# Earlier issue of the prologue's weight loads, folds and splits in a hand-synchronised cross-attention and spectral-FFN kernel

A Trainium2 kernel in raw Bass, reviewed for correctness before it was run.

## The reference

~~~python
import numpy as np
import jax
import jax.numpy as jnp
def _softmax(x, axis=-1):
    return jax.nn.softmax(x, axis=axis)
def _gelu(x):
    return jax.nn.gelu(x, approximate=True)
def _silu(x):
    return jax.nn.silu(x)
def _sigmoid(x):
    return jax.nn.sigmoid(x)
def _layernorm(x, axis=-1, eps=1e-05):
    m = jnp.mean(x, axis=axis, keepdims=True)
    v = jnp.var(x, axis=axis, keepdims=True)
    return (x - m) / jnp.sqrt(v + eps)
def _scatter_add(tgt, idx, src, axis=0):
    return tgt.at[idx].add(src)
def _segment_sum(src, seg, n):
    return jax.ops.segment_sum(src, seg, n)
kernel_name = 'mk_xattn_ffn_d1_seqx_r2_6088c4'
def setup_inputs(seed: int=0):
    np.random.seed(seed)
    _w = jnp.asarray
    def _rec_inputs():
        import jax
        import jax.numpy as jnp
        _rk = jax.random.key(seed)
        x = -0.0002928 + 1 * jax.random.normal(jax.random.fold_in(_rk, 1), (2, 2048, 512), jnp.float32)
        _lenS = 2048 - jax.random.randint(jax.random.fold_in(_rk, 7), (2,), 0, max(1, 2048 // 4) + 1, jnp.int32)
        _lenS2 = 128 - jax.random.randint(jax.random.fold_in(_rk, 8), (2,), 0, max(1, 128 // 4) + 1, jnp.int32)
        _ctx_1024P = jax.random.normal(jax.random.fold_in(_rk, 11), (2, 16, 512), jnp.float32)
        _ctx_1024c = jax.random.dirichlet(jax.random.fold_in(_rk, 511), 0.3 * jnp.ones((16,), jnp.float32), (2, 128))
        _ctx_1024t = jnp.einsum('bsk,bkd->bsd', _ctx_1024c, _ctx_1024P)
        _ctx_1024t = _ctx_1024t * jax.lax.rsqrt(jnp.mean(jnp.square(_ctx_1024t)) + 1e-12) * 0.953939
        ctx_1024 = -1.39393e-06 + 0.999914 * (_ctx_1024t + 0.3 * jax.random.normal(jax.random.fold_in(_rk, 611), (2, 128, 512), jnp.float32))
        _validS = jnp.arange(2048)[None, :] < _lenS[:, None]
        _validS2 = jnp.arange(128)[None, :] < _lenS2[:, None]
        _causal = jnp.tril(jnp.ones((2048, 2048), dtype=bool))
        mask_Bx1xSxS2_fk0 = jnp.where(jnp.broadcast_to(_validS2[:, None, None, :], (2, 1, 2048, 128)), 0.0, 1.0).astype(jnp.float32)
        return (x, ctx_1024, mask_Bx1xSxS2_fk0)
    x, ctx_1024, mask_Bx1xSxS2_fk0 = _rec_inputs()
    def _L0_xattn_setup():
        import jax, jax.numpy as jnp
        import numpy as np
        MODEL_SIZE = 512
        H = 16
        KEY_SIZE = MODEL_SIZE // H
        key = jax.random.key(seed)
        ks = jax.random.split(key, 12)
        B, Q, K, D = (2, 1024, 1024, MODEL_SIZE)
        s = 1.0 / np.sqrt(D)
        inp = {'decoder_output': jax.random.normal(ks[0], (B, Q, D), jnp.float32), 'encoder_output': jax.random.normal(ks[1], (B, K, D), jnp.float32), 'mask': jax.random.randint(ks[2], (B, 1, Q, K), 0, 2).astype(jnp.float32), 'wq_w': jax.random.normal(ks[3], (D, D), jnp.float32) * s, 'wq_b': jnp.zeros((D,), jnp.float32), 'wk_w': jax.random.normal(ks[4], (D, D), jnp.float32) * s, 'wk_b': jnp.zeros((D,), jnp.float32), 'wv_w': jax.random.normal(ks[5], (D, D), jnp.float32) * s, 'wv_b': jnp.zeros((D,), jnp.float32), 'wo_w': jax.random.normal(ks[6], (D, D), jnp.float32) * s, 'wo_b': jnp.zeros((D,), jnp.float32)}
        return inp
    _L0_xattn_all = _L0_xattn_setup()
    _L0_xattn_in = {k: v for k, v in _L0_xattn_all.items() if k in ('wq_w', 'wq_b', 'wk_w', 'wk_b', 'wv_w', 'wv_b', 'wo_w', 'wo_b')}
    del _L0_xattn_all
    def _L0_ffn_setup():
        import jax, jax.numpy as jnp
        import numpy as np
        B, N, D = (4, 1024, 512)
        SPARSITY = 0.01
        key = jax.random.key(seed)
        k1, k2, k3 = jax.random.split(key, 3)
        x = jax.random.normal(k1, (B, N, D), dtype=jnp.float32)
        spatial = jax.random.normal(k2, (D, D), dtype=jnp.float32) * 0.02
        freq = jnp.fft.fft(spatial, axis=-1)
        k = int(D * SPARSITY)
        mag = jnp.abs(freq)
        kth = jax.lax.top_k(mag, k)[0][:, -1:]
        w_sparse = jnp.where(mag >= kth, freq, 0.0 + 0j)
        bias = jax.random.normal(k3, (D,), dtype=jnp.float32) * 0.01
        return {'x': x, 'w_freq_real': jnp.real(w_sparse).astype(jnp.float32), 'w_freq_imag': jnp.imag(w_sparse).astype(jnp.float32), 'bias': bias}
    _L0_ffn_all = _L0_ffn_setup()
    _L0_ffn_in = {k: v for k, v in _L0_ffn_all.items() if k in ('w_freq_real', 'w_freq_imag', 'bias')}
    del _L0_ffn_all
    return {'x': x, 'ctx_1024': ctx_1024, 'mask_Bx1xSxS2_fk0': mask_Bx1xSxS2_fk0, 'L0_xattn_wq_w': _L0_xattn_in['wq_w'], 'L0_xattn_wq_b': _L0_xattn_in['wq_b'], 'L0_xattn_wk_w': _L0_xattn_in['wk_w'], 'L0_xattn_wk_b': _L0_xattn_in['wk_b'], 'L0_xattn_wv_w': _L0_xattn_in['wv_w'], 'L0_xattn_wv_b': _L0_xattn_in['wv_b'], 'L0_xattn_wo_w': _L0_xattn_in['wo_w'], 'L0_xattn_wo_b': _L0_xattn_in['wo_b'], 'L0_ffn_w_freq_real': _L0_ffn_in['w_freq_real'], 'L0_ffn_w_freq_imag': _L0_ffn_in['w_freq_imag'], 'L0_ffn_bias': _L0_ffn_in['bias']}
def reference(x, ctx_1024, mask_Bx1xSxS2_fk0, L0_xattn_wq_w, L0_xattn_wq_b, L0_xattn_wk_w, L0_xattn_wk_b, L0_xattn_wv_w, L0_xattn_wv_b, L0_xattn_wo_w, L0_xattn_wo_b, L0_ffn_w_freq_real, L0_ffn_w_freq_imag, L0_ffn_bias):
    import jax
    import jax.numpy as jnp
    def _L0_xattn_ref(decoder_output, encoder_output, mask, wq_w, wq_b, wk_w, wk_b, wv_w, wv_b, wo_w, wo_b):
        import jax, jax.numpy as jnp
        import numpy as np
        MODEL_SIZE = 512
        H = 16
        KEY_SIZE = MODEL_SIZE // H
        B, Qs, D = decoder_output.shape
        Ks = encoder_output.shape[1]
        q = decoder_output @ wq_w + wq_b
        k = encoder_output @ wk_w + wk_b
        v = encoder_output @ wv_w + wv_b
        q = q.reshape(B, Qs, H, KEY_SIZE).transpose(0, 2, 1, 3)
        k = k.reshape(B, Ks, H, KEY_SIZE).transpose(0, 2, 1, 3)
        v = v.reshape(B, Ks, H, KEY_SIZE).transpose(0, 2, 1, 3)
        score = jnp.einsum('bhqd,bhkd->bhqk', q, k) / jnp.sqrt(jnp.asarray(KEY_SIZE, (score_dtype := q.dtype)))
        score = score * mask
        score = jnp.where(score == 0, jnp.asarray(-1000000000.0, score_dtype), score)
        alignment = jax.nn.softmax(score, axis=-1)
        context = jnp.einsum('bhqk,bhkd->bhqd', alignment, v)
        context = context.transpose(0, 2, 1, 3).reshape(B, Qs, D)
        return context @ wo_w + wo_b
    def _L0_ffn_ref(x, w_freq_real, w_freq_imag, bias):
        import jax, jax.numpy as jnp
        import numpy as np
        B, N, D = (4, 1024, 512)
        SPARSITY = 0.01
        w = jax.lax.complex(w_freq_real, w_freq_imag)
        x_freq = jnp.fft.fft(x, axis=-1)
        y_freq = jnp.einsum('bnd,do->bno', x_freq, w)
        y = jnp.real(jnp.fft.ifft(y_freq, axis=-1))
        return y + bias
    x = x + _L0_xattn_ref(_layernorm(x, axis=-1), ctx_1024, mask_Bx1xSxS2_fk0, L0_xattn_wq_w, L0_xattn_wq_b, L0_xattn_wk_w, L0_xattn_wk_b, L0_xattn_wv_w, L0_xattn_wv_b, L0_xattn_wo_w, L0_xattn_wo_b)
    x = x + _L0_ffn_ref(_layernorm(x, axis=-1), L0_ffn_w_freq_real, L0_ffn_w_freq_imag, L0_ffn_bias)
    return x
_drawn_inputs = setup_inputs
def setup_inputs(seed=0):
    import zlib
    import numpy as np
    out = dict(_drawn_inputs(seed))
    spreads = {'L0_xattn_wq_b': (0.0, 0.439),
     'L0_xattn_wk_b': (0.0, 0.8),
     'L0_xattn_wv_b': (0.0, 0.1),
     'L0_xattn_wo_b': (0.0, 0.1)}
    factors = {'L0_ffn_bias': 8.0}
    for name, (base, spread) in spreads.items():
        noise = np.random.default_rng([zlib.crc32(name.encode()), seed]).standard_normal(out[name].shape)
        drawn = base * np.exp(spread * noise) if base else spread * noise
        out[name] = jnp.asarray(drawn.astype(out[name].dtype))
    for name, factor in factors.items():
        out[name] = (out[name] * factor).astype(out[name].dtype)
    return out
~~~

## The kernel before

This version passed the check below.

~~~python
from contextlib import ExitStack
import concourse.bass as bass
from concourse import mybir
ALU = mybir.AluOpType
ACT = mybir.ActivationFunctionType
AX = mybir.AxisListType
F32 = mybir.dt.float32
F32R = mybir.dt.float32r
F16 = mybir.dt.float16
D = 512
NB = 2
S = 2048
KEYS = 128
CH = 256
NC = NB * S // CH
NS = 4 * NC
V0, V1 = -13, NS + 15
NEG = 1e9
MASK_SCALE = 1e-9 / 32.0 ** 0.5
EPS = 1e-5
NX = 6
NM = 3
NZ = 3
NO = 4
def plan():
    fills, slots, held = [], {}, []
    early = {
        -10: [("CT", 0), ("CT", 1)],
        -9: [("K", 0)],
        -8: [("K", 1)],
        -4: [("V", 0)], -3: [("V", 1)],
        0: [("U", 0)], 1: [("U", 1)], 2: [("U", 2), ("U", 3)],
        3: [("M", 0)], 4: [("M", 1)], 5: [("M", 2)], 6: [("M", 3)],
    }
    for v in range(V0, V1):
        c, r = divmod(v, 4)
        g = {
            0: [("Q", c + 1, 1), ("WO", c - 2, 0), ("XT", c + 2, 0)],
            1: [("XT", c + 2, 1), ("WO", c - 2, 1)],
            2: [("T2", c - 2, 0), ("Q", c + 2, 0), ("FF", c - 3, 1)],
            3: [("T2", c - 2, 1), ("FF", c - 2, 0)],
        }[r]
        g = [f for f in g if 0 <= f[1] < NC] + early.get(v, [])
        base = len(fills)
        fills += g
        gs = [("G", base + i) for i in range(len(g))]
        if g and g[0][0] in ("U", "M"):
            gs = [None] + gs
        items = [i for i in gs[:1] if i]
        if 0 <= v - 2 < NS:
            items += [("PT", v - 2, 0), ("PT", v - 2, 1)]
        items += gs[1:2]
        if 0 <= v + 1 < NS:
            items += [("S", v + 1, 0), ("S", v + 1, 1)]
        if 0 <= v - 3 < NS:
            items += [("PV", v - 3)]
        items += gs[2:]
        here = [base + i for i in range(len(g))]
        late = here[-1:] if g and g[-1][0] in ("XT", "FF") else []
        here = here[:len(here) - len(late)]
        now = 0 if g and g[0][0] in ("U", "M") else 1
        slots[v] = (items, held, here[:now], here[now:])
        held = late
    return fills, slots
def stats_slot(c, t):
    return (-12, -7, -3)[c] if c < 3 else 4 * (c - 4) + 3 if t == 0 else 4 * (c - 3) + 2
def norm_slot(c):
    return (-9, -7, -2)[c] if c < 3 else 4 * (c - 3) + 3
def build(nc, x, ctx_in, mask, wq, bq, wk, bk, wv, bv, wo, bo, lparts, tables, bf, eye, out):
    fills, slots = plan()
    at = {f: n for n, f in enumerate(fills)}
    with ExitStack() as stack:
        def sem(name):
            return stack.enter_context(nc.semaphore(name))
        base = 16512
        top = nc.sbuf_usable_end
        stack.enter_context(nc.sbuf_tensor("arena", [128, (top - base) // 4 - 16], F32))
        pos = [base]
        def sb(name, shape, dt, where=None):
            n = 2 if dt == F16 else 4
            for s in shape[1:]:
                n *= s
            n = (n + 31) // 32 * 32
            a = pos[0] if where is None else where
            if where is None:
                pos[0] += n
            assert a + n <= top, (name, a + n, top)
            return nc.alloc_sbuf_tensor_at(name, shape, dt, offset=a), a
        xs, _ = sb("xs", [128, NX, 2, D], F32)
        xn, _ = sb("xn", [128, 2, D], F32)
        xth, _ = sb("xth", [128, 4, CH], F32R)
        xtl, _ = sb("xtl", [128, 4, CH], F32R)
        wqh, _ = sb("wqh", [128, 4, D], F32R)
        wql, _ = sb("wql", [128, 4, D], F32R)
        woh, _ = sb("woh", [128, 4, D], F32R)
        wol, _ = sb("wol", [128, 4, D], F32R)
        mh, _ = sb("mh", [128, 4, D], F32R)
        ml, _ = sb("ml", [128, 4, D], F32R)
        qh, _ = sb("qh", [128, 4, CH], F16)
        ql, _ = sb("ql", [128, 4, CH], F16)
        qs0, _ = sb("qs0", [128, 4, 4, CH], F16)
        qs1, a_qs1 = sb("qs1", [128, 4, 4, CH], F16)
        qs = [qs0, qs1]
        ks, _ = sb("ks", [128, 4, 4, NB, KEYS], F16)
        vs, _ = sb("vs", [128, NB, D], F32)
        ones, _ = sb("ones", [128, 128], F32)
        ident, _ = sb("ident", [128, 128], F32)
        ms, _ = sb("ms", [128, NM, 2, KEYS], F32)
        zs, a_zs = sb("zs", [128, NZ, 2, 4, KEYS], F32)
        pt, a_pt = sb("pt", [128, 2, 4, CH], F32)
        rec, _ = sb("rec", [128, 2, CH], F32)
        ch, a_ch = sb("ch", [128, 2, 4, CH], F32R)
        cl, _ = sb("cl", [128, 2, 4, CH], F32R)
        x1, _ = sb("x1", [128, NO, D], F32)
        x1n, _ = sb("x1n", [128, 2, D], F32)
        rzb, _ = sb("rzb", [128, 2, 8, 32], F32)
        cn, _ = sb("cn", [128, 2, CH], F32)
        x1h, a_x1h = sb("x1h", [128, 2, 4, 128], F32R)
        x1l, _ = sb("x1l", [128, 2, 4, 128], F32R)
        bob, _ = sb("bob", [128, D], F32)
        bfb, _ = sb("bfb", [128, D], F32)
        bqc, _ = sb("bqc", [128, 4], F32)
        bkc, _ = sb("bkc", [128, 4], F32)
        bvr, _ = sb("bvr", [1, D], F32)
        half, _ = sb("half", [128, 2], F32)
        st1, _ = sb("st1", [128, 2, 6], F32)
        ag1, _ = sb("ag1", [128, 2, 2, 2], F32)
        sm1, _ = sb("sm1", [128, 2, 3, 2], F32)
        st2, _ = sb("st2", [128, 2, 6], F32)
        ag2, _ = sb("ag2", [128, 2, 2], F32)
        sm2, _ = sb("sm2", [128, 2, 4], F32)
        nmin, _ = sb("nmin", [128, 4, 8], F32)
        nbias, _ = sb("nbias", [128, 4, 8], F32)
        zsum, _ = sb("zsum", [128, 4, 8], F32)
        rz, _ = sb("rz", [128, 4, 8], F32)
        us, a_us = sb("us", [128, 4, D], F32)
        wvs, a_wv = sb("wvs", [128, 4, D], F32)
        wks, _ = sb("wks", [128, 4, D], F32, a_zs)
        cxs, _ = sb("cxs", [128, NB, D], F32, a_zs + 8192)
        cxt, _ = sb("cxt", [128, NB, 4, KEYS], F32, a_pt)
        kh, _ = sb("kh", [128, 4, NB, KEYS], F16, a_qs1)
        kl, _ = sb("kl", [128, 4, NB, KEYS], F16, a_qs1 + 2048)
        lp, _ = sb("lp", [128, 16, 512], F32, a_ch)
        assert a_ch + 32768 == a_x1h
        tb, _ = sb("tb", [128, 4, D], F32, a_x1h)
        wqs, _ = sb("wqs", [128, 4, D], F32, a_us)
        wos, _ = sb("wos", [128, 4, D], F32, a_wv)
        bank = [stack.enter_context(nc.psum_tensor(f"bank{i}", [128, 512], F32)) for i in range(8)]
        A, PB, CX, G = bank[0:2], bank[2:4], bank[4], bank[5:8]
        d_x = [sem(f"d_x{i}") for i in range(NX)]
        d_m = [sem(f"d_m{i}") for i in range(NM)]
        d_q = [sem(f"d_q{i}") for i in range(2)]
        d_o = [sem(f"d_o{i}") for i in range(NO)]
        d_eye, d_cx, d_wk, d_wv, d_wo, d_bb = (sem(f"d_{n}") for n in ("eye", "cx", "wk", "wv", "wo", "bb"))
        d_wq = [sem(f"d_wq{i}") for i in range(2)]
        d_b, d_tb, d_ks = (sem(f"d_{n}") for n in ("b", "tb", "ks"))
        d_lp = [sem(f"d_lp{i}") for i in range(4)]
        g_done, sc_done, pt_done, pv_done = (sem(n) for n in ("g_done", "sc_done", "pt_done", "pv_done"))
        g_hi, ex_done, pt_copied, ch_done = (sem(n) for n in ("g_hi", "ex_done", "pt_copied", "ch_done"))
        w_hi, rc_done = sem("w_hi"), sem("rc_done")
        g_free, tt_done, eq_done, mn_done = (sem(n) for n in ("g_free", "tt_done", "eq_done", "mn_done"))
        rz_done, cn_done, s1_done, a1_done, s2_done, a2_done, w_lo = (
            sem(n) for n in ("rz_done", "cn_done", "s1_done", "a1_done", "s2_done", "a2_done", "w_lo"))
        p_const, p_ms, p_nb, p_cl, p_n1, p_xb, p_n2, p_x1b, p_sm, p_l, p_rz = (
            sem(n) for n in ("p_const", "p_ms", "p_nb", "p_cl", "p_n1", "p_xb", "p_n2", "p_x1b", "p_sm", "p_l", "p_rz"))
        hi_count = {}
        for n, f in enumerate(fills):
            if f[0] in ("XT", "Q", "T2", "M", "K"):
                hi_count[n] = len(hi_count) + 1
        def tile_of(c, t):
            return 2 * c + t
        x_d = x.rearrange("b (c t p) d -> p (b c) t d", t=2, p=128)
        m_d = mask.rearrange("b o (c t p) k -> p (b o c) t k", t=2, p=128)
        o_d = out.rearrange("b (n p) d -> p (b n) d", p=128)
        def w_view(w):
            return w.rearrange("(k p) n -> p k n", p=128)
        block = stack.enter_context(nc.Block())
        @block.sync
        def _(sp):
            def load_x(c):
                if c >= NX:
                    sp.wait_ge(g_free, at["WO", c - NX, 1] + 1)
                sp.dma_start(xs[:, c % NX], x_d[:, c]).then_inc(d_x[c % NX], 16)
            def load_mask(c):
                if c >= NM:
                    sp.wait_ge(tt_done, 2 * (4 * (c - NM) + 3) + 2)
                sp.dma_start(ms[:, c % NM], m_d[:, c]).then_inc(d_m[c % NM], 16)
            def stack_q(c):
                sp.wait_ge(g_free, at["Q", c, 1] + 1)
                if c == 1:
                    sp.wait_ge(d_ks, 12 * 16)
                if c >= 2:
                    sp.wait_ge(sc_done, 2 * (4 * (c - 2) + 3) + 2)
                for j in range(4):
                    for k, src in enumerate((qh, ql, qh)):
                        sp.dma_start(qs[c % 2][32 * k:32 * k + 32, :, j, :],
                                     src[32 * j:32 * j + 32, :, :]).then_inc(d_q[c % 2], 16)
            def store(c, t):
                n = tile_of(c, t)
                sp.wait_ge(g_free, at["FF", c, t] + 1)
                sp.dma_start(o_d[:, n], x1[:, n % NO, :]).then_inc(d_o[n % NO], 16)
            def load_parts(i):
                sp.dma_start(lp[:, 4 * i:4 * i + 4, :], lparts[:, 4 * i:4 * i + 4, :]).then_inc(d_lp[i], 16)
            sp.dma_start(cxs[:], ctx_in.rearrange("b k d -> k b d")).then_inc(d_cx, 16)
            sp.dma_start(ident[:], eye).then_inc(d_eye, 16)
            sp.dma_start(wks[:], w_view(wk)).then_inc(d_wk, 16)
            load_x(0)
            sp.dma_start(bqc[:], bq).then_inc(d_b, 16)
            sp.dma_start(bkc[:], bk).then_inc(d_b, 16)
            sp.dma_start(bvr[:], bv.rearrange("(o n) -> o n", o=1)).then_inc(d_b, 16)
            for i in range(2):
                sp.dma_start(wqs[:, 2 * i:2 * i + 2], w_view(wq)[:, 2 * i:2 * i + 2]).then_inc(d_wq[i], 16)
            load_x(1)
            sp.dma_start(bob[:], bo.rearrange("(o n) -> o n", o=1).broadcast_to([128, D])).then_inc(d_bb, 16)
            sp.dma_start(bfb[:], bf.rearrange("(o n) -> o n", o=1).broadcast_to([128, D])).then_inc(d_bb, 16)
            sp.dma_start(wvs[:], w_view(wv)).then_inc(d_wv, 16)
            load_mask(0)
            load_x(2)
            sp.wait_ge(g_free, at["K", 1] + 1)
            for j in range(4):
                for k, src in enumerate((kh, kh, kl)):
                    sp.dma_start(ks[32 * k:32 * k + 32, :, j, :, :].rearrange("p g b k -> p g (b k)"),
                                 src[32 * j:32 * j + 32].rearrange("p g b k -> p g (b k)")).then_inc(d_ks, 16)
            for i in range(2):
                load_parts(i)
            for v in range(V0, V1):
                c, r = divmod(v, 4)
                if r == 1 and 0 <= c + 1 < NC:
                    stack_q(c + 1)
                if v == -3:
                    sp.dma_start(tb[:], tables).then_inc(d_tb, 16)
                if v == 0:
                    sp.wait_ge(g_done, at["V", 1] + 1)
                    sp.dma_start(wos[:], w_view(wo)).then_inc(d_wo, 16)
                if r == 2 and 3 <= c + 4 < NC:
                    load_x(c + 4)
                if v == -2:
                    load_parts(2)
                    load_parts(3)
                if r == 0 and 1 <= c + 1 < NC:
                    load_mask(c + 1)
                if r == 0 and 0 <= c - 3 < NC:
                    store(c - 3, 0)
                if r == 3 and 0 <= c - 3 < NC:
                    store(c - 3, 1)
            for i in range(NO):
                sp.wait_ge(d_o[i], 16 * len(range(i, 2 * NC, NO)))
        @block.tensor
        def _(pe):
            def split_mm(o, pairs):
                mm = []
                for (h, l), (m, n) in pairs:
                    mm += [(h, m), (h, n), (l, m)]
                for i, (a, b) in enumerate(mm):
                    last = pe.matmul(o, a, b, start=(i == 0), stop=(i == len(mm) - 1))
                return last
            def full_mm(o, pairs):
                for i, (a, b) in enumerate(pairs):
                    last = pe.matmul(o, a, b, start=(i == 0), stop=(i == len(pairs) - 1))
                return last
            def fill(n):
                kind, c, *rest = fills[n]
                f = rest[0] if rest else 0
                o = G[n % 3]
                if n >= 3:
                    pe.wait_ge(g_free, n - 2)
                if kind == "CT":
                    if c == 0:
                        pe.wait_ge(d_eye, 16)
                        pe.wait_ge(d_cx, 16)
                    for k in range(4):
                        last = pe.transpose(o[:, 128 * k:128 * k + 128], cxs[:, c, 128 * k:128 * k + 128], ident[:])
                elif kind == "K":
                    pe.wait_ge(d_wk, 16)
                    pe.wait_ge(g_free, at["CT", 1] + 1)
                    for i in range(2):
                        g = 2 * c + i
                        last = full_mm(o[:, 256 * i:256 * i + 256],
                                       [(wks[:, k, 128 * g:128 * g + 128], cxt[:, :, k, :]) for k in range(4)])
                elif kind == "V":
                    pe.wait_ge(d_wv, 16)
                    pe.wait_ge(d_b, 3 * 16)
                    pe.wait_ge(p_const, 1)
                    last = full_mm(o[:], [(cxt[:, c, k, :], wvs[:, k, :]) for k in range(4)]
                                   + [(ones[0:1, :], bvr[:])])
                elif kind == "U":
                    pe.wait_ge(p_l, 6 if c < 2 else 12)
                    pe.wait_ge(d_tb, 16)
                    u, dt = divmod(c, 2)
                    pairs = []
                    for part in range(2):
                        for k in range(2):
                            lhs = lp[:, 4 * (2 * u + part), 256 * k + 128 * dt:256 * k + 128 * dt + 128]
                            pairs.append((lhs, tb[:, 2 * part + k, :]))
                    last = full_mm(o[:], pairs)
                elif kind == "M":
                    pe.wait_ge(g_free, at["U", 3] + 1)
                    last = full_mm(o[:], [(us[:, k, 128 * c:128 * c + 128], tb[:, k, :]) for k in range(4)])
                elif kind == "XT":
                    pe.wait_ge(p_n1, 2 * c + 2)
                    for i in range(2):
                        for t in range(2):
                            a = 256 * i + 128 * t
                            k = 2 * f + i
                            last = pe.transpose(o[:, a:a + 128], xn[:, t, 128 * k:128 * k + 128], ident[:])
                elif kind == "Q":
                    pe.wait_ge(w_lo, 2)
                    pe.wait_ge(g_free, at["XT", c, 1] + 1)
                    for i in range(2):
                        g = slice(128 * (2 * f + i), 128 * (2 * f + i) + 128)
                        last = split_mm(o[:, 256 * i:256 * i + 256],
                                        [((wqh[:, k, g], wql[:, k, g]), (xth[:, k, :], xtl[:, k, :]))
                                         for k in range(4)])
                elif kind == "WO":
                    pe.wait_ge(w_lo, 4)
                    pe.wait_ge(ch_done, 4 * c + 4)
                    pe.wait_ge(p_cl, 4 * c + 4)
                    g = slice(128 * f, 128 * f + 128)
                    last = split_mm(o[:], [((ch[:, c % 2, k, g], cl[:, c % 2, k, g]), (woh[:, k, :], wol[:, k, :]))
                                           for k in range(4)])
                elif kind == "T2":
                    pe.wait_ge(p_n2, tile_of(c, f) + 1)
                    for k in range(4):
                        last = pe.transpose(o[:, 128 * k:128 * k + 128], x1n[:, f, 128 * k:128 * k + 128], ident[:])
                elif kind == "FF":
                    pe.wait_ge(g_free, max(at["T2", c, f], at["M", 3]) + 1)
                    last = split_mm(o[:], [((x1h[:, f, k, :], x1l[:, f, k, :]), (mh[:, k, :], ml[:, k, :]))
                                           for k in range(4)])
                last.then_inc(g_done, 1)
            def scores(s, t):
                n = 2 * s + t
                c, g = divmod(s, 4)
                if s == 0:
                    pe.wait_ge(d_ks, 12 * 16)
                if g == 0:
                    pe.wait_ge(d_q[c % 2], 12 * 16 * (c // 2 + 1))
                if n >= 2:
                    pe.wait_ge(tt_done, n - 1)
                for j in range(4):
                    last = pe.matmul(A[n % 2][:, 128 * j:128 * j + 128], qs[c % 2][0:96, g, j, 128 * t:128 * t + 128],
                                     ks[0:96, g, j, c // (NC // NB), :], start=True, stop=True)
                last.then_inc(sc_done, 1)
            def turn(s, f):
                n = 2 * s + f
                pe.wait_ge(ex_done, s + 1)
                if n >= 2:
                    pe.wait_ge(pt_copied, n - 1)
                for i in range(2):
                    for t in range(2):
                        a = 256 * i + 128 * t
                        last = pe.transpose(PB[f][:, a:a + 128], zs[:, s % NZ, t, 2 * f + i, :], ident[:])
                last.then_inc(pt_done, 1)
            def weigh(s):
                c, g = divmod(s, 4)
                b = c // (NC // NB)
                pe.wait_ge(pt_copied, 2 * s + 2)
                if s >= 1:
                    pe.wait_ge(cn_done, s)
                else:
                    pe.wait_ge(g_free, at["V", 1] + 1)
                pe.wait_ge(p_rz, s + 1)
                for t in range(2):
                    pe.transpose(CX[:, 256 + 128 * t:384 + 128 * t],
                                 rzb[:, s % 2, 4 * t:4 * t + 4, :], ident[:])
                for j in range(4):
                    h = 32 * (4 * g + j)
                    last = pe.matmul(CX[32 * j:32 * j + 32, 0:256], vs[:, b, h:h + 32],
                                     pt[:, s % 2, j, :], start=True, stop=True)
                last.then_inc(pv_done, 1)
            for v in range(V0, V1):
                for item in slots[v][0]:
                    if item[0] == "S":
                        scores(*item[1:])
                    elif item[0] == "G":
                        fill(item[1])
                    elif item[0] == "PT":
                        turn(*item[1:])
                    else:
                        weigh(item[1])
        @block.scalar
        def _(act):
            def hi(n):
                if n not in hi_count:
                    return
                kind, c, *rest = fills[n]
                f = rest[0] if rest else 0
                src = G[n % 3]
                act.wait_ge(g_done, n + 1)
                if kind == "XT":
                    last = act.copy(xth[:, 2 * f:2 * f + 2, :], src[:])
                elif kind == "T2":
                    last = act.copy(x1h[:, f, :, :], src[:])
                elif kind == "M":
                    last = act.copy(mh[:, c, :], src[:])
                elif kind == "K":
                    if c == 0:
                        act.wait_ge(d_b, 3 * 16)
                    for i in range(2):
                        g = 2 * c + i
                        last = act.activation(kh[:, g], src[:, 256 * i:256 * i + 256].rearrange(
                            "p (b k) -> p b k", b=NB), ACT.Identity, bias=bkc[:, g:g + 1])
                elif kind == "Q":
                    if f == 0 and c >= 1:
                        act.wait_ge(d_q[(c - 1) % 2], 12 * 16 * ((c - 1) // 2 + 1))
                    for i in range(2):
                        g = 2 * f + i
                        last = act.activation(qh[:, g, :], src[:, 256 * i:256 * i + 256], ACT.Identity,
                                              bias=bqc[:, g:g + 1])
                last.then_inc(g_hi, 1)
            def exps(s, t):
                if t == 0:
                    act.wait_ge(p_nb, s + 1)
                for j in range(4):
                    z = zs[:, s % NZ, t, j, :]
                    i = 4 * t + j
                    last = act.activation(z, z, ACT.Exp, bias=nbias[:, s % 4, i:i + 1], scale=-NEG,
                                          accum_out=zsum[:, s % 4, i:i + 1])
                if t == 1:
                    last.then_inc(ex_done, 1)
            def copy_pt(s, f):
                act.wait_ge(pt_done, 2 * s + f + 1)
                if f == 0 and s >= 2:
                    act.wait_ge(pv_done, s - 1)
                act.copy(pt[:, s % 2, 2 * f:2 * f + 2, :], PB[f][:]).then_inc(pt_copied, 1)
            def copy_rec(s):
                act.wait_ge(pv_done, s + 1)
                act.copy(rec[:, s % 2, :], CX[:, 256:512]).then_inc(rc_done, 1)
            def ctx_hi(s):
                c, g = divmod(s, 4)
                act.wait_ge(cn_done, s + 1)
                if g == 0 and c >= 2:
                    act.wait_ge(g_done, at["WO", c - 2, 1] + 1)
                act.copy(ch[:, c % 2, g, :], cn[:, s % 2, :]).then_inc(ch_done, 1)
            for v in range(V0, V1):
                held, first, rest = slots[v][1:]
                if v == -7:
                    for i in range(2):
                        k = slice(2 * i, 2 * i + 2)
                        act.wait_ge(d_wq[i], 16)
                        act.copy(wqh[:, k], wqs[:, k]).then_inc(w_hi, 1)
                if v == 4:
                    act.wait_ge(d_wo, 16)
                    act.copy(woh[:], wos[:]).then_inc(w_hi, 1)
                if 0 <= v - 4 < NS:
                    copy_rec(v - 4)
                for n in held:
                    hi(n)
                if 0 <= v - 1 < NS:
                    exps(v - 1, 0)
                for n in first:
                    hi(n)
                if 0 <= v - 2 < NS:
                    copy_pt(v - 2, 0)
                    copy_pt(v - 2, 1)
                if 0 <= v - 1 < NS:
                    exps(v - 1, 1)
                if 0 <= v - 4 < NS:
                    ctx_hi(v - 4)
                for n in rest:
                    hi(n)
        @block.vector
        def _(dve):
            def lo(n):
                kind, c, *rest = fills[n]
                f = rest[0] if rest else 0
                src = G[n % 3]
                if n in hi_count:
                    dve.wait_ge(g_hi, hi_count[n])
                else:
                    dve.wait_ge(g_done, n + 1)
                if kind == "CT":
                    last = dve.tensor_copy(cxt[:, c], src[:].rearrange("p (k n) -> p k n", k=4))
                elif kind == "V":
                    last = dve.tensor_copy(vs[:, c, :], src[:])
                elif kind == "U":
                    last = dve.tensor_scalar(us[:, c, :], src[:], 1.0 / D, None, ALU.mult)
                elif kind == "M":
                    last = dve.tensor_tensor(ml[:, c, :], src[:], mh[:, c, :].bitcast(F32), ALU.subtract)
                elif kind == "XT":
                    last = dve.tensor_tensor(xtl[:, 2 * f:2 * f + 2, :],
                                             src[:].rearrange("p (k n) -> p k n", k=2),
                                             xth[:, 2 * f:2 * f + 2, :].bitcast(F32), ALU.subtract)
                elif kind == "T2":
                    last = dve.tensor_tensor(x1l[:, f, :, :], src[:].rearrange("p (k n) -> p k n", k=4),
                                             x1h[:, f, :, :].bitcast(F32), ALU.subtract)
                elif kind == "K":
                    for i in range(2):
                        g = 2 * c + i
                        last = dve.scalar_tensor_tensor(
                            out=kl[:, g], in0=src[:, 256 * i:256 * i + 256].rearrange("p (b k) -> p b k", b=NB),
                            scalar=bkc[:, g:g + 1], in1=kh[:, g], op0=ALU.add, op1=ALU.subtract)
                elif kind == "Q":
                    for i in range(2):
                        g = 2 * f + i
                        last = dve.scalar_tensor_tensor(
                            out=ql[:, g, :], in0=src[:, 256 * i:256 * i + 256], scalar=bqc[:, g:g + 1],
                            in1=qh[:, g, :], op0=ALU.add, op1=ALU.subtract)
                elif kind == "WO":
                    n1 = tile_of(c, f)
                    dve.wait_ge(p_xb, n1 + 1)
                    if n1 >= NO:
                        dve.wait_ge(d_o[n1 % NO], 16 * (n1 // NO))
                    last = dve.tensor_tensor(x1[:, n1 % NO, :], src[:], xs[:, c % NX, f, :], ALU.add)
                elif kind == "FF":
                    n1 = tile_of(c, f)
                    dve.wait_ge(p_x1b, n1 + 1)
                    last = dve.tensor_tensor(x1[:, n1 % NO, :], src[:], x1[:, n1 % NO, :], ALU.add)
                last.then_inc(g_free, 1)
            def mask_mul(s, t):
                n = 2 * s + t
                c = s // 4
                dve.wait_ge(sc_done, n + 1)
                dve.wait_ge(p_ms, c + 1)
                if t == 0 and s >= NZ:
                    dve.wait_ge(pt_done, 2 * (s - NZ) + 2)
                dve.tensor_tensor(zs[:, s % NZ, t], A[n % 2][:].rearrange("p (h k) -> p h k", h=4),
                                  ms[:, c % NM, t, :].unsqueeze(1).broadcast_to([128, 4, KEYS]),
                                  ALU.mult).then_inc(tt_done, 1)
            def zero_to_neg(s):
                z = zs[:, s % NZ].rearrange("p t h k -> p (t h k)")
                dve.wait_ge(tt_done, 2 * s + 2)
                dve.scalar_tensor_tensor(out=z, in0=z, scalar=0.0, in1=z, op0=ALU.is_equal,
                                         op1=ALU.subtract).then_inc(eq_done, 1)
            def least(s):
                dve.wait_ge(eq_done, s + 1)
                dve.tensor_reduce(nmin[:, s % 4, :], zs[:, s % NZ].rearrange("p t h k -> p (t h) k"),
                                  AX.X, ALU.min).then_inc(mn_done, 1)
            def recip(s):
                dve.wait_ge(ex_done, s + 1)
                dve.reciprocal(rz[:, s % 4, :], zsum[:, s % 4, :]).then_inc(rz_done, 1)
            def ctx_norm(s):
                dve.wait_ge(rc_done, s + 1)
                if s >= 2:
                    dve.wait_ge(p_cl, s - 1)
                dve.tensor_tensor(cn[:, s % 2, :], CX[:, 0:256], rec[:, s % 2, :], ALU.mult).then_inc(cn_done, 1)
            def stats1(c, t):
                n = tile_of(c, t)
                if t == 0:
                    dve.wait_ge(d_x[c % NX], 16 * (c // NX + 1))
                    if c >= 2:
                        dve.wait_ge(p_n1, 2 * (c - 2) + 2)
                if n >= 2:
                    dve.wait_ge(a1_done, n - 1)
                dve.bn_stats(st1[:, t, :], xs[:, c % NX, t, :]).then_inc(s1_done, 1)
            def mean1(c, t):
                n = tile_of(c, t)
                dve.wait_ge(s1_done, n + 1)
                dve.bn_aggr(ag1[:, c % 2, t, :], st1[:, t, :]).then_inc(a1_done, 1)
            def stats2(c, t):
                n = tile_of(c, t)
                dve.wait_ge(g_free, at["WO", c, t] + 1)
                if n >= 2:
                    dve.wait_ge(p_n2, n - 1)
                dve.bn_stats(st2[:, t, :], x1[:, n % NO, :]).then_inc(s2_done, 1)
            def mean2(c, t):
                n = tile_of(c, t)
                dve.wait_ge(s2_done, n + 1)
                dve.bn_aggr(ag2[:, t, :], st2[:, t, :]).then_inc(a2_done, 1)
            for v in range(V0, V1):
                c, r = divmod(v, 4)
                held, first, rest = slots[v][1:]
                if v == -7:
                    for i in range(2):
                        k = slice(2 * i, 2 * i + 2)
                        dve.wait_ge(w_hi, i + 1)
                        dve.tensor_tensor(wql[:, k], wqs[:, k], wqh[:, k].bitcast(F32), ALU.subtract).then_inc(w_lo, 1)
                if 0 <= v < NS:
                    mask_mul(v, 0)
                    mask_mul(v, 1)
                for n in held:
                    lo(n)
                if 0 <= v < NS:
                    zero_to_neg(v)
                if 0 <= v - 4 < NS:
                    ctx_norm(v - 4)
                for n in first:
                    lo(n)
                if 0 <= v < NS:
                    least(v)
                for n in rest:
                    lo(n)
                tasks = []
                tasks += [(stats1, mean1, a, t) for a in range(NC) for t in range(2) if stats_slot(a, t) == v]
                if r == 0 and 0 <= c - 2 < NC:
                    tasks.append((stats2, mean2, c - 2, 0))
                if r == 1 and 0 <= c - 2 < NC:
                    tasks.append((stats2, mean2, c - 2, 1))
                for stats, _, *ct in tasks:
                    stats(*ct)
                if 0 <= v - 2 < NS:
                    recip(v - 2)
                for _, mean, *ct in tasks:
                    mean(*ct)
                if v in (6, 7):
                    k = slice(2 * (v - 6), 2 * (v - 6) + 2)
                    dve.wait_ge(w_hi, 3)
                    dve.tensor_tensor(wol[:, k], wos[:, k], woh[:, k].bitcast(F32), ALU.subtract).then_inc(w_lo, 1)
        @block.gpsimd
        def _(pool):
            small = [0]
            def step(ins):
                small[0] += 1
                ins.then_inc(p_sm, 1)
                pool.wait_ge(p_sm, small[0])
            def norm1(c):
                pool.wait_ge(a1_done, 2 * c + 2)
                a, m = ag1[:, c % 2], sm1[:, c % 2]
                step(pool.tensor_scalar(m[:, 0, :], a[:, :, 1], EPS, None, ALU.add))
                step(pool.tensor_tensor(m[:, 1, :], m[:, 0, :], half[:], ALU.pow))
                step(pool.tensor_scalar(m[:, 2, :], a[:, :, 0], -1.0, None, ALU.mult))
                if c >= 1:
                    pool.wait_ge(g_done, at["XT", c - 1, 1] + 1)
                for t in range(2):
                    pool.tensor_scalar(xn[:, t, :], xs[:, c % NX, t, :], m[:, 2, t:t + 1], m[:, 1, t:t + 1],
                                       ALU.add, ALU.mult).then_inc(p_n1, 1)
            def add_bo(c, t):
                if c == 0 and t == 0:
                    pool.wait_ge(d_bb, 2 * 16)
                pool.wait_ge(p_n1, 2 * c + t + 1)
                z = xs[:, c % NX, t, :]
                pool.tensor_tensor(z, z, bob[:], ALU.add).then_inc(p_xb, 1)
            def norm2(c, t):
                n = tile_of(c, t)
                pool.wait_ge(a2_done, n + 1)
                m = sm2[:, t]
                step(pool.tensor_scalar(m[:, 0:1], ag2[:, t, 1:2], EPS, None, ALU.add))
                step(pool.tensor_tensor(m[:, 1:2], m[:, 0:1], half[:, 0:1], ALU.pow))
                step(pool.tensor_scalar(m[:, 2:3], ag2[:, t, 0:1], -1.0, None, ALU.mult))
                if n >= 2:
                    pool.wait_ge(g_done, at["T2", c - 1, t] + 1)
                z = x1[:, n % NO, :]
                pool.tensor_scalar(x1n[:, t, :], z, m[:, 2:3], m[:, 1:2], ALU.add, ALU.mult).then_inc(p_n2, 1)
                pool.wait_ge(p_n2, n + 1)
                pool.tensor_tensor(z, z, bfb[:], ALU.add).then_inc(p_x1b, 1)
            def scale_mask(c):
                pool.wait_ge(d_m[c % NM], 16 * (c // NM + 1))
                z = ms[:, c % NM]
                pool.tensor_scalar(z, z, MASK_SCALE, None, ALU.mult).then_inc(p_ms, 1)
            def bias(s):
                pool.wait_ge(mn_done, s + 1)
                if s >= 4:
                    pool.wait_ge(ex_done, s - 3)
                pool.tensor_scalar(nbias[:, s % 4, :], nmin[:, s % 4, :], NEG, None, ALU.mult).then_inc(p_nb, 1)
            def spread(s):
                pool.wait_ge(rz_done, s + 1)
                if s >= 2:
                    pool.wait_ge(pv_done, s - 1)
                pool.tensor_copy(rzb[:, s % 2], rz[:, s % 4, :].unsqueeze(2).broadcast_to([128, 8, 32])).then_inc(p_rz, 1)
            def ctx_lo(s):
                c, g = divmod(s, 4)
                pool.wait_ge(ch_done, s + 1)
                pool.tensor_tensor(cl[:, c % 2, g, :], cn[:, s % 2, :], ch[:, c % 2, g, :].bitcast(F32),
                                   ALU.subtract).then_inc(p_cl, 1)
            def fold(q):
                o1, o2 = ((ALU.add, ALU.add), (ALU.subtract, ALU.add),
                          (ALU.add, ALU.subtract), (ALU.subtract, ALU.subtract))[q]
                pool.wait_ge(d_lp[q], 16)
                for i, (a, b, o) in enumerate(((0, 1, o1), (2, 3, o1), (0, 2, o2))):
                    if i == 2:
                        pool.wait_ge(p_l, 3 * q + 2)
                    a, b = 4 * q + a, 4 * q + b
                    pool.tensor_tensor(lp[:, a, :], lp[:, a, :], lp[:, b, :], o).then_inc(p_l, 1)
            pool.memset(ones[:], 1.0).then_inc(p_const, 1)
            pool.memset(half[:], -0.5).then_inc(p_const, 1)
            pool.wait_ge(p_const, 2)
            for v in range(V0, V1):
                c, r = divmod(v, 4)
                if 0 <= v - 3 < NS:
                    spread(v - 3)
                if r == 1 and 0 <= c - 2 < NC:
                    norm2(c - 2, 0)
                if r == 2 and 0 <= c - 2 < NC:
                    norm2(c - 2, 1)
                for a in range(NC):
                    if norm_slot(a) == v:
                        norm1(a)
                if 0 <= v < NS:
                    bias(v)
                if 0 <= v - 4 < NS:
                    ctx_lo(v - 4)
                if r == 2 and 0 <= c + 1 < NC:
                    scale_mask(c + 1)
                if r == 3 and 0 <= c + 3 < NC:
                    add_bo(c + 3, 0)
                if r == 0 and 0 <= c + 2 < NC:
                    add_bo(c + 2, 1)
                for q in {-3: [0], -2: [1], 0: [2], 1: [3]}.get(v, []):
                    fold(q)
def host_layout(wr, wi):
    import numpy as np
    n = D // 2
    k = np.arange(n)
    p, q = k, (D - k) % D
    z = np.zeros((n, n), wr.dtype)
    def four(m):
        return [m[np.ix_(p, p)].copy(), m[np.ix_(q, p)].copy(), m[np.ix_(p, q)].copy(), m[np.ix_(q, q)].copy()]
    l1 = four(wr)
    a, b, c, d = four(wi)
    a[0], b[0], c[0], d[0] = wr[n, p], z[0], wr[n, q], z[0]
    l2 = [a, b, c, d]
    c, d, a, b = four(wi)
    a[:, 0], b[:, 0], c[:, 0], d[:, 0] = wr[p, n], wr[q, n], z[0], z[0]
    l3 = [a, b, c, d]
    a, b, c, d = four(wr)
    a[0], b[0], c[0], d[0] = wi[n, q], wi[n, p], z[0], z[0]
    a[:, 0], b[:, 0], c[:, 0], d[:, 0] = wi[p, n], wi[q, n], z[0], z[0]
    a[0, 0], b[0, 0] = wr[n, n], z[0, 0]
    l4 = [a, b, c, d]
    parts = np.stack([m.reshape(2, 128, n).transpose(1, 0, 2).reshape(128, 2 * n) for m in l1 + l2 + l3 + l4], 1)
    return np.ascontiguousarray(parts)
def dft_tables():
    import numpy as np
    n = D // 2
    kj = np.outer(np.arange(n), np.arange(D)) % D
    c, s = np.cos(2 * np.pi * kj / D), np.sin(2 * np.pi * kj / D)
    c[0] = 0.5
    s[0] = 1.0 - 2.0 * (np.arange(D) % 2)
    t = np.concatenate([c, s]).astype(np.float32).reshape(4, 128, D).transpose(1, 0, 2)
    return np.ascontiguousarray(t)
def kernel(x, ctx_1024, mask_Bx1xSxS2_fk0, L0_xattn_wq_w, L0_xattn_wq_b, L0_xattn_wk_w, L0_xattn_wk_b,
           L0_xattn_wv_w, L0_xattn_wv_b, L0_xattn_wo_w, L0_xattn_wo_b, L0_ffn_w_freq_real,
           L0_ffn_w_freq_imag, L0_ffn_bias):
    import numpy as np
    import concourse.bacc as bacc
    from concourse.bass_utils import run_bass_kernel_spmd
    nc = bacc.Bacc("TRN2", target_bir_lowering=False, num_devices=1)
    arrays = {
        "in_x": x, "in_ctx": ctx_1024, "in_mask": mask_Bx1xSxS2_fk0,
        "in_wq": L0_xattn_wq_w, "in_bq": L0_xattn_wq_b, "in_wk": L0_xattn_wk_w, "in_bk": L0_xattn_wk_b,
        "in_wv": L0_xattn_wv_w, "in_bv": L0_xattn_wv_b, "in_wo": L0_xattn_wo_w, "in_bo": L0_xattn_wo_b,
        "in_lparts": host_layout(np.asarray(L0_ffn_w_freq_real), np.asarray(L0_ffn_w_freq_imag)),
        "in_tables": dft_tables(), "in_bf": L0_ffn_bias, "in_eye": np.eye(128, dtype=np.float32),
    }
    for n in ("in_bq", "in_bk"):
        arrays[n] = np.asarray(arrays[n]).reshape(4, 128).T
    arrays = {n: np.ascontiguousarray(a) for n, a in arrays.items()}
    args = [nc.dram_tensor(n, a.shape, mybir.dt.from_np(a.dtype), kind="ExternalInput").ap()
            for n, a in arrays.items()]
    args.append(nc.dram_tensor("out_0", (NB, S, D), F32, kind="ExternalOutput").ap())
    build(nc, *args)
    r = run_bass_kernel_spmd(nc, [arrays], core_ids=[0])
    return r.results[0]["out_0"]
~~~

## The change

The change pulls the setup work for the folded FFN matrix forward so that it overlaps with the idle stretch before the first attention step. The first two groups of weight parts and the DFT tables are loaded before the key-stacking copies. The GpSimd folds run one to three slots earlier, and the four U products are spread over slots -2, -1, 1 and 2. The high and low split of wq moves from slot -7 to slot -9, and the first LayerNorm statistics move from slot -12 to slot -10, where the data they wait for should be arriving.

~~~diff
--- before.py
+++ after.py
@@ -28,10 +28,9 @@
         -10: [("CT", 0), ("CT", 1)],
         -9: [("K", 0)],
         -8: [("K", 1)],
         -4: [("V", 0)], -3: [("V", 1)],
-        0: [("U", 0)], 1: [("U", 1)], 2: [("U", 2), ("U", 3)],
-        3: [("M", 0)], 4: [("M", 1)], 5: [("M", 2)], 6: [("M", 3)],
+        -2: [("U", 0)], -1: [("U", 1)], 1: [("U", 2)], 2: [("U", 3)], 3: [("M", 0)], 4: [("M", 1)], 5: [("M", 2)], 6: [("M", 3)],
     }
     for v in range(V0, V1):
         c, r = divmod(v, 4)
         g = {
@@ -62,9 +61,9 @@
         slots[v] = (items, held, here[:now], here[now:])
         held = late
     return fills, slots
 def stats_slot(c, t):
-    return (-12, -7, -3)[c] if c < 3 else 4 * (c - 4) + 3 if t == 0 else 4 * (c - 3) + 2
+    return (-10, -7, -3)[c] if c < 3 else 4 * (c - 4) + 3 if t == 0 else 4 * (c - 3) + 2
 def norm_slot(c):
     return (-9, -7, -2)[c] if c < 3 else 4 * (c - 3) + 3
 def build(nc, x, ctx_in, mask, wq, bq, wk, bk, wv, bv, wo, bo, lparts, tables, bf, eye, out):
     fills, slots = plan()
@@ -215,21 +214,20 @@
             sp.dma_start(bfb[:], bf.rearrange("(o n) -> o n", o=1).broadcast_to([128, D])).then_inc(d_bb, 16)
             sp.dma_start(wvs[:], w_view(wv)).then_inc(d_wv, 16)
             load_mask(0)
             load_x(2)
+            for i in range(2):
+                load_parts(i)
+            sp.dma_start(tb[:], tables).then_inc(d_tb, 16)
             sp.wait_ge(g_free, at["K", 1] + 1)
             for j in range(4):
                 for k, src in enumerate((kh, kh, kl)):
                     sp.dma_start(ks[32 * k:32 * k + 32, :, j, :, :].rearrange("p g b k -> p g (b k)"),
                                  src[32 * j:32 * j + 32].rearrange("p g b k -> p g (b k)")).then_inc(d_ks, 16)
-            for i in range(2):
-                load_parts(i)
             for v in range(V0, V1):
                 c, r = divmod(v, 4)
                 if r == 1 and 0 <= c + 1 < NC:
                     stack_q(c + 1)
-                if v == -3:
-                    sp.dma_start(tb[:], tables).then_inc(d_tb, 16)
                 if v == 0:
                     sp.wait_ge(g_done, at["V", 1] + 1)
                     sp.dma_start(wos[:], w_view(wo)).then_inc(d_wo, 16)
                 if r == 2 and 3 <= c + 4 < NC:
@@ -432,9 +430,9 @@
                     act.wait_ge(g_done, at["WO", c - 2, 1] + 1)
                 act.copy(ch[:, c % 2, g, :], cn[:, s % 2, :]).then_inc(ch_done, 1)
             for v in range(V0, V1):
                 held, first, rest = slots[v][1:]
-                if v == -7:
+                if v == -9:
                     for i in range(2):
                         k = slice(2 * i, 2 * i + 2)
                         act.wait_ge(d_wq[i], 16)
                         act.copy(wqh[:, k], wqs[:, k]).then_inc(w_hi, 1)
@@ -558,9 +556,9 @@
                 dve.bn_aggr(ag2[:, t, :], st2[:, t, :]).then_inc(a2_done, 1)
             for v in range(V0, V1):
                 c, r = divmod(v, 4)
                 held, first, rest = slots[v][1:]
-                if v == -7:
+                if v == -9:
                     for i in range(2):
                         k = slice(2 * i, 2 * i + 2)
                         dve.wait_ge(w_hi, i + 1)
                         dve.tensor_tensor(wql[:, k], wqs[:, k], wqh[:, k].bitcast(F32), ALU.subtract).then_inc(w_lo, 1)
@@ -683,9 +681,9 @@
                 if r == 3 and 0 <= c + 3 < NC:
                     add_bo(c + 3, 0)
                 if r == 0 and 0 <= c + 2 < NC:
                     add_bo(c + 2, 1)
-                for q in {-3: [0], -2: [1], 0: [2], 1: [3]}.get(v, []):
+                for q in {-6: [0], -5: [1], -1: [2], 0: [3]}.get(v, []):
                     fold(q)
 def host_layout(wr, wi):
     import numpy as np
     n = D // 2
~~~

## The check

The check is the build for the chip, then a run in the instruction-level simulator with its race detector on. The run must end, and the outputs must be finite and agree with the reference within bounds. The ways it can end:

A. it passes
B. a data race: two accesses to the same memory (SBUF, PSUM or DRAM) that nothing orders, a PSUM bank conflict among them
C. a semaphore race: a wait that different increments can meet, or an increment or clear that is not ordered with a wait and can change what the wait sees
D. deadlock or hang: instructions wait on each other for ever, whether the build finds the cycle, the simulator stops, or the run times out
E. NaN or inf turns up in an output or on the way
F. wrong values: finite, but they differ from the reference by more than the check allows
G. a read of memory that was never written or still holds another tile's data, or an access out of bounds
H. the build refuses the kernel: no space, an operand or instruction that the hardware rules do not allow, or a check of the builder such as low-precision accumulation
I. the chip stops the program with an error

## The review, before the run

The main risk is that moving fills renumbers `at`, rotates the G banks and changes which fills are held over. The second risk is the overlaid memory: `lp` over ch/cl/x1/x1n/rzb/cn, `tb` over x1h/x1l, `wqs` over `us`.

**Fill order.** Let Q(1,0)=q. The order is now U0=q+1, U1=q+2, Q(1,1)=q+3, XT(2,0)=q+4, XT(2,1)=q+5, U2=q+6, Q(2,0)=q+7, U3=q+8, M0=q+9.
- At v=0 the list no longer ends in U, so XT(2,0) becomes `late` and is held to v=1.
- ACT and DVE both handle held, then first, then rest. They see XT(2,0), XT(2,1), U2, which is PE order, so the `g_hi` and `g_free` counts stay aligned. Later slots already use this shape.
- At v=-1 the list begins with U, so `gs = [None] + gs` puts U1 before S(0) and `now = 0` puts it in `rest`.

**G bank reuse.** `pe.wait_ge(g_free, n - 2)` frees fill n-3.
- U0 needs XT(1,1), U1 needs V1, and XT(2,0) needs U0, all freed by DVE at v=-3 or -2.
- U2 needs Q(1,1), freed at DVE v=0. U3 needs XT(2,1), freed at DVE v=1. M0 needs U2, and also U3 through its own wait.
- None of these waits on a later slot of PE.

**Deadlock around U2, the place that deserves the least trust.**
- U2 at PE v=1 waits `p_l` 12, so it needs fold(3) at Pool v=0. That fold comes after `bias(0)`, which waits `mn_done` 1 from DVE v=0.
- DVE v=0 needs S(0) from PE v=-1 and Q(1,1) from PE v=0. Neither depends on U2.
- Parts 2 and 3 are issued by SP at v=-2. The only nearby wait ahead of them is stack_q(0), on Q(0,1), freed at DVE v=-4. The chain closes.

**U0 and U1.** They need `p_l` 6, from folds at Pool v=-6 and -5, and `d_tb`. The lp 0, lp 1 and tb loads are issued before SP's first wait. Pool reaches those slots after norm1(1), which needs only XT(0,1) at PE v=-7 and the statistics at DVE v=-7.

**lp overlay (32768 bytes).** Parts 0-3 are ch, 4-7 cl, 8-11 x1, 12-13 x1n, 14 rzb and 15 cn.
- Nothing else lives there before v=3, so loading early overwrites nothing.
- spread(0) writes rzb at Pool v=3 after `rz_done` 1. recip(0) at DVE v=2 follows lo(U2), whose `g_done` follows `p_l` 12, so fold(3) has finished reading part 14.
- cn is written by DVE at v=4, after lo(U2). ch is written by ACT after `cn_done`, hence after lo(U1). cl follows `ch_done`.
- x1 and x1n are written from v=8 onward, after U3.

**tb overlay.** x1h is first written by T2 at v=10, after M3 at v=6. The DMA now starts earlier into unused bytes.

**us over wqs.** lo(U0) now writes `us` at DVE v=-2. ACT's reads of wqs end in `w_hi`, which DVE waits on at v=-9. DVE's own reads complete before Q(0,0) passes `w_lo` 2 on PE, and that precedes `g_done` of U0. This is ordered.

**wq split at v=-9.** ACT waits `d_wq[i]`, whose DMA has no wait ahead of it. DVE waits `w_hi` 1 and 2, then takes lo(K0) after ACT's hi(K0). Both engines put the split before K0, so there is no cross wait. The `w_hi` total of 3 and `w_lo` total of 4 are unchanged.

**Statistics at v=-10.** They run after both CT copies and wait `d_x[0]`. norm1(0) at Pool v=-9 waits `a1_done` 2, and XT(0,0) at PE v=-8 waits `p_n1` 2. The order of statistics, norm1(0) and XT(0,0), and the counts, match the old ones.

**xth reuse.** XT(2,0) still follows Q(1,1) in PE order, so `g_done` protects the overwrite.

**p_l.** Pool still folds q=0,1,2,3 in order, so waits of 3q+2, 6 and 12 each name one set of increments.

**Numerics.** Every product, operand and accumulation order is the same as before. Shapes and allocations do not change.

Chances: A 94%, B 2%, C 1%, D 2%, E 0.2%, F 0.4%, G 0.2%, H 0.1%, I 0.1%.
Forecast: A.

## The result

The version passed the check.

## Which parts matter

Each of these was run through the same check:

- the change without its part at lines 32 to 33 (from `0: [("U", 0)], 1: [("U", 1)], 2: [("U", 2), ("U", 3)],`) of the kernel before: passed the check
- the change without its part at lines 219 to 225 (from `sp.wait_ge(g_free, at["K", 1] + 1)`) of the kernel before: deadlocked ("DeadlockException: Deadlock detected! / simulate(): machine quiescent with 48 timeline(s) still parked — deadlock: /   core 0 I-159: parked on SemWait { wait: SyncWait { sync_type: semaphore, id: 140, ant_name: Some("g_free"), wait_mode: sem_ge_imm, wait_value: Some(16), wait_reg: None }, receive_overhead_ns: 0 }")
- the change without its part at lines 230 to 231 (from `if v == -3:`) of the kernel before: failed with a data race ("RaceCondition: Single-core race (core 0) / WRITE(tb_103) without proper synchronization with prior op WRITE(tb_103) that updates d_tb to 16, but this WRITE only waited on d_tb >= 0. Both are SDMA packets (numbered per (queue, engine) ring, over the whole run, in the order their producers registered them): prior is packets on HWDGE queue of SP (qSPDynamicHW) engines 0,1,2,3,4,5,6,7,8,9,10,11,12,13,14,15 (#17 on engine 0); current is packets on HWDGE queue of SP (qSPDynamicHW) engines 0,1,2,3,4,5,6,7,8,9,10,11,12,13,14,15 (#42 on engine 0): same ring (engi")

## Why

**The tables' load is one move made of two edits, and the runs decide it.** The new version issues `sp.dma_start(tb[:], tables).then_inc(d_tb, 16)` after `load_x(2)` and deletes the copy under `if v == -3:`. Exactly one load therefore raises `d_tb` to 16, and both the U fills and, through U3, the M fills depend on it.

With the part at lines 219 to 225 left out, the early load is missing while the late one is still deleted. Nothing increments `d_tb`, and PE's first U fill stops at `pe.wait_ge(d_tb, 16)`. Counting `plan()` gives CT 0-1, K0 2, XT(0,0) 3, K1 4, XT(0,1) 5, Q(0,0) 6, Q(0,1) 7, XT(1,0) 8, V0 9, XT(1,1) 10, V1 11, Q(1,0) 12, U0 13, U1 14 and Q(1,1) 15. U0 stands in slot -2 and Q(1,1) in slot 0 of PE's program, so Q(1,1) is never freed.

The printed wait on `g_free` 16 matches SP's `sp.wait_ge(g_free, at["Q", c, 1] + 1)` for c = 1. The message does not name the engine. This is a wait with no remaining producer, not a cycle. In that variant the part loads still exist behind the K1 wait, and by the code that wait alone does not stop them.

With lines 230 to 231 left out, both loads exist. The tool reports the second `WRITE(tb_103)` racing the first, because the queue does not order these two writes.

**The new U order is compatible but not required.** With the old U slots and everything else new, the check passed. In the full version U2 is fill 18, on PE at slot 1, and waits `pe.wait_ge(p_l, 6 if c < 2 else 12)`. The last fold is on Pool at slot 0, after `bias(0)`. That needs `least(0)` on DVE, which follows lo of Q(1,1). Scores 0 and Q(1,1) both precede U2 in PE order, so the chain closes.

Placing U2 in slot -1 after U1 would break it. PE would wait there ahead of Q(1,1), DVE would stop at lo of U2 in the same slot, ahead of `least(0)`, and Pool would never reach `fold(3)`. Not run.

**The held fill keeps its order.** XT(2,0) now ends slot 0 and is held to slot 1. ACT and DVE both walk held, first, rest, giving fills 16, 17, 18, which is PE's order. The `g_hi` and `g_free` counts therefore still name the same fills.

**The overlays are clear when the loads land.** `lp` covers ch, cl, x1, x1n, rzb and cn, and the earliest later write there is `spread(0)` at slot 3. It waits `rz_done`, and `recip(0)` on DVE follows lo of U2, which needed `p_l` 12. `tb` covers x1h and x1l, first written by T2 in slot 10, after M3 in slot 6. `us` covers `wqs`: U0 follows Q(0,0) on PE, and Q(0,0) waits `pe.wait_ge(w_lo, 2)`, after both splits have read `wqs`.

**The later statistics keep one slot of slack.** At slot -10 they come before `norm1(0)` and XT(0,0). Slot -8 would deadlock: DVE handles the `first` fill XT(0,0) before its tasks, and that fill waits for `p_n1` from those statistics. Not run.

No run isolates the earlier folds, the earlier wq split or the later statistics. Their safety rests on the full pass and on reading the waits. No timing is shown, so any gain is unsettled.

## On a chip

No chip run is shown. The Trainium skill's "DMA: Bandwidth & Descriptors" says all issued DMAs share the same 16 engines, so whether about 3 MiB of earlier loads delays other prologue traffic is open. Whether the float32r splits give the same accuracy there rests on nothing shown.

## The review in hindsight

The forecast was right. Its central step was following U2's wait for `p_l` 12 through `fold(3)`, `bias(0)` and DVE slot 0, and showing that none of these needs U2. The relative fill numbers and the `lp` overlay map also agree with a full count from the code.

There is one real gap. For the tables' load the review says that "The lp 0, lp 1 and tb loads are issued before SP's first wait" and that "The DMA now starts earlier into unused bytes." It never notes that the old load under `if v == -3:` is gone, so that `d_tb` is raised once and `tb` is written once. Of the three parts that were left out in turn, the two that make up this pairing are the ones whose absence fails: without the early load the kernel deadlocks, and with both loads it races. The review gave least trust to the U2 chain, which holds as it said.

## What to carry to other kernels

When a load is moved, count its issues afterwards: none leaves a wait with no producer, and two with no wait between them make a write race even on one queue. When fills are renumbered, check that every engine still walks them in one order, since counting semaphores name fills only by position. When a consumer moves earlier, follow its wait back through each engine's program and confirm that no step sits behind the consumer itself.
